# A change to a kernel

A Trainium2 kernel in raw Bass. Each change is traced through the code before it is run; then its result is given, and at the end why.

## The inputs

From the reference program:

~~~python
kernel_name = 'mk_adaln_d1_jaxref_r8_40161d'
_drawn_inputs = setup_inputs
def setup_inputs(seed: int=0):
    np.random.seed(seed)
    _w = jnp.asarray
    def _L0_attn_setup():
        import jax, jax.numpy as jnp
        import numpy as np
        B, L, E, H = (4, 128, 128, 16)
        D = E // H
        SPARSITY = 0.4
        NEG_INF = jnp.float32(-1e+30)
        key = jax.random.key(seed)
        ks = jax.random.split(key, 8)
        s = 0.02
        return {'hidden_states': jax.random.normal(ks[0], (B, L, E), jnp.float32), 'qkv_w': jax.random.normal(ks[1], (3 * E, E), jnp.float32) * s, 'qkv_b': jax.random.normal(ks[2], (3 * E,), jnp.float32) * s, 'r_w1': jax.random.normal(ks[3], (E // 4, E), jnp.float32) * s, 'r_b1': jax.random.normal(ks[4], (E // 4,), jnp.float32) * s, 'r_w2': jax.random.normal(ks[5], (H, E // 4), jnp.float32) * s, 'r_b2': jax.random.normal(ks[6], (H,), jnp.float32) * s}
    _L0_attn_in = _L0_attn_setup()
    def _L0_ffn_setup():
        import jax, jax.numpy as jnp
        import numpy as np
        B, T, D, E = (4, 128, 128, 8)
        HD = 4 * D
        key = jax.random.key(seed)
        k1, k2, k3, k4 = jax.random.split(key, 4)
        std = 0.5 * D ** (-0.5)
        bound = 3.0 ** 0.5 * std
        x = jax.random.normal(k1, (B, T, D), dtype=jnp.float32)
        router_w = jax.random.normal(k2, (E, D), dtype=jnp.float32) * 0.02
        expert_fc = jax.random.uniform(k3, (E, D, HD), dtype=jnp.float32, minval=-bound, maxval=bound)
        expert_proj = jax.random.normal(k4, (E, D, HD), dtype=jnp.float32) * 0.02
        return {'x': x, 'router_w': router_w, 'expert_fc': expert_fc, 'expert_proj': expert_proj}
    _L0_ffn_in = _L0_ffn_setup()
    _L0_c = _w((lambda *s: np.random.randn(*s).astype(np.float32) * 0.05)(1, 128))
    _L0_wmod = _w((lambda *s: np.random.randn(*s).astype(np.float32) * 0.05)(128, 6 * 128) * 128 ** (-0.5))
    _d = {'L0_attn_hidden_states': _L0_attn_in['hidden_states'], 'L0_attn_qkv_w': _L0_attn_in['qkv_w'], 'L0_attn_qkv_b': _L0_attn_in['qkv_b'], 'L0_attn_r_w1': _L0_attn_in['r_w1'], 'L0_attn_r_b1': _L0_attn_in['r_b1'], 'L0_attn_r_w2': _L0_attn_in['r_w2'], 'L0_attn_r_b2': _L0_attn_in['r_b2'], 'L0_ffn_router_w': _L0_ffn_in['router_w'], 'L0_ffn_expert_fc': _L0_ffn_in['expert_fc'], 'L0_ffn_expert_proj': _L0_ffn_in['expert_proj'], 'L0_c': _L0_c, 'L0_wmod': _L0_wmod}
    _x0 = _d['L0_attn_hidden_states']
    _d['L0_attn_hidden_states'] = jax.random.normal(jax.random.fold_in(jax.random.key(seed), 1), (1, 2048, 128), dtype=_x0.dtype)
    del _x0
    return _d
def setup_inputs(seed=0):
    import zlib
    import numpy as np
    out = dict(_drawn_inputs(seed))
    spreads = {}
    factors = {'L0_attn_qkv_w': 8.0,
     'L0_attn_qkv_b': 8.0,
     'L0_attn_r_w1': 8.0,
     'L0_attn_r_b1': 8.0,
     'L0_attn_r_w2': 8.0}
    for name, (base, spread) in spreads.items():
        noise = np.random.default_rng([zlib.crc32(name.encode()), seed]).standard_normal(out[name].shape)
        drawn = base * np.exp(spread * noise) if base else spread * noise
        out[name] = jnp.asarray(drawn.astype(out[name].dtype))
    for name, factor in factors.items():
        out[name] = (out[name] * factor).astype(out[name].dtype)
    return out
~~~

## The kernel

This version passes the check below. Parts that the changes do not touch are left out, as marked.

~~~python
import itertools
from contextlib import ExitStack
import concourse.bass as bass
from concourse import mybir
P = 128
F32 = mybir.dt.float32
BF16 = mybir.dt.bfloat16
FP16 = mybir.dt.float16
I32 = mybir.dt.int32
U32 = mybir.dt.uint32
ALU = mybir.AluOpType
ACT = mybir.ActivationFunctionType
AX = mybir.AxisListType
L = 2048
E = 128
H = 16
D = E // H
KEEP = int(L * 0.4)
NT = L // P
NP = H // 2
# ... lines 21 to 24 left out
BLOCKS = 7
STEPS = 13
# ... lines 27 to 29 left out
PARTS = 3
KROWS = 6 * D
SROWS = KROWS + PARTS
KTCOLS = 7 * P
ROWS = 32
GROUPS = P // ROWS
CODES = GROUPS * BLOCKS
NQ = 4
CHUNK = L // NQ
NCH = NP * NQ
UPC = 16
LEAD = 28
KSTEPS = 7
# ... lines 43 to 48 stand in the diff
    return 2 * s if s < SHARED else 12 if s == SHARED else 2 * (s - SHARED - 1) + 1
def unit_order():
# ... lines 51 to 56 left out
ORDER = unit_order()
NU = len(ORDER)
LAST = [max(u for u in range(NU) if ORDER[u][0] == n) for n in range(NCH)]
# ... lines 60 to 68 left out
RING_USE = ring_table()
RING_AT = {use: pos for pos, use in enumerate(RING_USE)}
NE = 8
HD = 4 * E
# ... lines 73 to 78 stand in the diff
def constants():
    import numpy as np
    p = np.arange(P)
    cols = {}
    cols["ident"] = np.eye(P)
# ... lines 84 to 94 left out
    add = np.zeros((P, NP, STEPS))
    for i in range(NP):
        add[:, i, :6] = 2 * i
        add[:, i, 7:] = 2 * i + 1
        add[:, i, 6] = np.where(p < REM, 2 * i, np.where(p >= GAP, 2 * i + 1, 1 << 20))
    cols["row_add"] = add.reshape(P, -1)
    cols["shift"] = (np.where(p % H % 2 == 0, 0, GAP) - 1.0 - NOT_KEPT)[:, None]
    holds = ((p < REM) | (p >= GAP))
# ... lines 103 to 112 stand in the diff
    cols["steps"] = np.broadcast_to(st.reshape(1, -1), (P, 4 * (ROUNDS + 1)))
    at, n = {}, 0
    for k, v in cols.items():
        at[k] = (n, n + v.shape[1])
# ... lines 117 to 119 left out
def build(nc, x, w_q, w_kv, b_q, b_kv, w_r1, b_r1, w_r2, b_r2, c_col, wmod, w_route, w_fc, w_proj, const, out):
    _, at = constants()
# ... lines 122 to 125 left out
    with ExitStack() as ctx:
        def sb(name, shape, dt=F32):
            return ctx.enter_context(nc.sbuf_tensor(name, shape, dt))
        def ps(name, shape, dt=F32):
            return ctx.enter_context(nc.psum_tensor(name, shape, dt))
        def sem(name):
            return ctx.enter_context(nc.semaphore(name))
        X = sb("X", [P, NT, E])
# ... lines 134 to 148 left out
        ones = sb("ones", [P, P])
# ... lines 150 to 188 left out
        G = sb("G", [P, 2, STEPS, 2 * D])
# ... lines 190 to 192 left out
        VS = sb("VS", [P, 2, STEPS, 32])
        KT = sb("KT", [P, 2, KTCOLS], BF16)
        QS = sb("QS", [P, 2, L], BF16)
# ... lines 196 to 200 left out
        MT = sb("MT", [2 * PARTS * 4, 2, P], BF16)
        PR = sb("PR", [P, KSTEPS, 1024])
        flat = PR[:, :, :].rearrange("p k c -> p (k c)")
        work = flat.rearrange("p (n c) -> p n c", c=CT)
        count_scratch = work[:, 0:3, :]
# ... lines 206 to 211 stand in the diff
        gate = sb("gate", [P, 2, E])
        gsign = sb("gsign", [P, 2, E])
# ... lines 214 to 216 left out
        WROUTE = sb("WROUTE", [P, NE])
        lowerb = sb("lowerb", [P, P], BF16)
# ... lines 219 to 234 stand in the diff
        number16 = sb("number16", [P, NT], FP16)
        in_tile = sb("in_tile", [P, 2, NT, SLOT_TILES], FP16)
        empty = sb("empty", [P, SLOT_TILES])
        owner = sb("owner", [P, SLOT_TILES], I32)
        TE = sb("TE", [P, SLOT_TILES, NE])
# ... lines 240 to 252 left out
        ST = ps("ST", [P, 2, 1024])
        SC = ps("SC", [P, RING, 512])
        OP = ps("OP", [P, 512])
        MP, MI = SC[:, 1, :], SC[:, 2, :]
        def bank(pos):
            return SC[:, pos % RING, :]
        def bank16(pos):
            return SC[:, pos % RING, :].bitcast(BF16)
# ... lines 261 to 267 stand in the diff
            return ST[0:2 * PARTS * 4, (KSTEPS * (n - 1) + 3) % 2, 512:576].bitcast(BF16)
# ... lines 269 to 275 stand in the diff
        ident, same_head, before = cc("ident"), cc("same_head"), cc("before")
        token, row_add, steps = cc("token"), cc("row_add"), cc("steps")
# ... lines 278 to 287 left out
        mt_ready = sem("mt_ready")
        mrow = sem("mrow")
# ... lines 290 to 299 left out
        v_ready = sem("v_ready")
        o_norm = sem("o_norm")
        gathered = sem("gathered")
        k_step = sem("k_step")
        ktr_done = sem("ktr_done")
        prep_ready = sem("prep_ready")
        pv_done = sem("pv_done")
        v_step = sem("v_step")
        rec_ready = sem("rec_ready")
        prepared0 = sem("prepared0")
        gate_ready = sem("gate_ready")
        gated = sem("gated")
# ... lines 312 to 314 left out
        lanes_ready = sem("lanes_ready")
# ... lines 316 to 337 left out
        code_copied = sem("code_copied")
        ktr_odd = sem("ktr_odd")
# ... lines 340 to 345 stand in the diff
        exp_done = sem("exp_done")
        xt2_done = sem("xt2_done")
# ... lines 348 to 378 left out
        tail_step = sem("tail_step")
        xn2_ready = sem("xn2_ready")
        route_done = sem("route_done")
        oh_ready = sem("oh_ready")
# ... lines 383 to 389 left out
        block = ctx.enter_context(nc.Block())
# ... lines 391 to 394 left out
        def _(sp):
            for g in range(4):
                sp.dma_start(X[:, 4 * g:4 * g + 4, :], x_t[:, 4 * g:4 * g + 4, :]).then_inc(x_in[g], 16)
# ... lines 398 to 409 left out
            sp.wait_ge(qparts_out, 16 * PARTS)
            sp.wait_ge(qs_zero, 2)
            def load_q(i):
                for e in range(2):
                    src = q_parts_dram[2 * i + e:2 * i + e + 1, :, :, :].rearrange("h a d l -> (h a d) l")
                    for row, k in ((0, 3), (3, 2), (5, 1)):
                        sp.dma_start(QS[64 * e + D * row:64 * e + D * (row + k), i % 2, :],
                                     src[0:D * k, :]).then_inc([qs_even, qs_odd][i % 2], 16)
# ... lines 418 to 424 stand in the diff
            load_q(0)
            load_q(1)
# ... lines 427 to 431 left out
            for n in range(NCH):
                if n % NQ == 0 and 1 <= n // NQ < NP - 1:
                    sp.wait_ge(st_filled, KSTEPS * n)
# ... lines 435 to 443 left out
            sp.wait_ge(added, 16 * SLOT_TILES)
        @block.gpsimd
        def _(pool):
# ... lines 447 to 449 left out
            nc.gpsimd.memset(VS[:, :, :, :], 0.0).then_inc(pool_step, 1)
# ... lines 451 to 465 left out
            for b in range(2):
# ... lines 467 to 470 left out
                nc.gpsimd.memset(VS[:, b, 0:12:2, D:D + 1], 1.0).then_inc(pool_step, 1)
                pool.wait_ge(pool_step, next_step())
                nc.gpsimd.memset(VS[:, b, 1:12:2, 16 + D:16 + D + 1], 1.0).then_inc(pool_step, 1)
                pool.wait_ge(pool_step, next_step())
                nc.gpsimd.tensor_copy(VS[0:64, b, 12, D:D + 1], holds[0:64, :]).then_inc(pool_step, 1)
                pool.wait_ge(pool_step, next_step())
                nc.gpsimd.tensor_copy(VS[64:128, b, 12, 16 + D:16 + D + 1], holds[64:128, :]).then_inc(pool_step, 1)
                pool.wait_ge(pool_step, next_step())
            nc.gpsimd.tensor_copy(place16[:, :, :], cc("place").rearrange("p (q a) -> p q a", a=1)
                                  .to_broadcast([P, ROWS, NT])).then_inc(place_ready, 1)
# ... lines 481 to 484 left out
            def gathers(i, tiles=range(STEPS), fetched=gathered):
                pool.wait_ge(idx_ready, i + 1)
                if i >= 2:
                    pool.wait_ge(v_ready, i)
                    pool.wait_ge(o_norm, 2 * (i - 2))
                for s in tiles:
                    if i >= 2:
                        pool.wait_ge(exp_done, KSTEPS * GATHER_FROM[i] + 2 * s + 1)
                    pool.indirect_dma_start(
                        G[:, i % 2, slot_of(s), :], None, kv_dram,
                        bass.IndirectOffsetOnAxis(ap=idx[:, i, s:s + 1].bitcast(U32), axis=0),
                        bounds_check=L * H - 1, oob_is_err=False).then_inc(fetched, 16)
# ... lines 497 to 502 stand in the diff
                    return ap.rearrange("p s (a d) -> p s a d", a=1).to_broadcast([P, STEPS, n, D])
                def stack(c, n):
                    return KS[:, b, :, D * c:D * (c + n)].rearrange("p s (a d) -> p s a d", a=n)
                nc.gpsimd.tensor_tensor(G[:, b, :, :], G[:, b, :, :], BG[:, i, :, :], ALU.add).then_inc(k_step, 1)
                pool.wait_ge(k_step, steps_done + 1)
                if i >= 2:
                    pool.wait_ge(ktr_done, i - 1)
                nc.gpsimd.tensor_copy(stack(0, 3), rep(k, 3)).then_inc(k_step, 1)
                pool.wait_ge(k_step, steps_done + 2)
                nc.gpsimd.tensor_tensor(KR[:, b, 0, :, :], k, KS[:, b, :, 0:D], ALU.subtract).then_inc(k_step, 1)
                pool.wait_ge(k_step, steps_done + 3)
                nc.gpsimd.tensor_copy(stack(3, 2), rep(KR[:, b, 0, :, :], 2)).then_inc(k_step, 1)
                pool.wait_ge(k_step, steps_done + 4)
                nc.gpsimd.tensor_tensor(KR[:, b, 1, :, :], KR[:, b, 0, :, :], KS[:, b, :, 3 * D:4 * D],
                                        ALU.subtract).then_inc(k_step, 1)
                pool.wait_ge(k_step, steps_done + 5)
                nc.gpsimd.tensor_copy(stack(5, 1), rep(KR[:, b, 1, :, :], 1)).then_inc(k_step, 1)
                pool.wait_ge(k_step, steps_done + 6)
                nc.gpsimd.tensor_copy(RS[0:64, b, 0:64], KS[0:64, b, 12, :]).then_inc(k_step, 1)
                pool.wait_ge(k_step, steps_done + 7)
# ... lines 523 to 530 stand in the diff
                nc.gpsimd.tensor_copy(VS[:, b, 0:12:2, 0:D], G[:, b, 0:12:2, D:2 * D]).then_inc(v_step, 1)
                pool.wait_ge(v_step, 3 * i + 1)
                nc.gpsimd.tensor_copy(VS[:, b, 1:12:2, 16:16 + D], G[:, b, 1:12:2, D:2 * D]).then_inc(v_step, 1)
                pool.wait_ge(v_step, 3 * i + 2)
                nc.gpsimd.tensor_copy(VS[0:64, b, 12, 0:D], G[0:64, b, 12, D:2 * D]).then_inc(v_step, 1)
                pool.wait_ge(v_step, 3 * i + 3)
                nc.gpsimd.tensor_copy(VS[64:128, b, 12, 16:16 + D], G[64:128, b, 12, D:2 * D])\
                    .then_inc(v_ready, 1)
            def weighted(i):
                pool.wait_ge(rec_ready, i + 1)
                pool.wait_ge(v_ready, min(i + 3, NP))
                for e in range(2):
                    nc.gpsimd.tensor_tensor(AT[:, :, 2 * D * i + D * e:2 * D * i + D * (e + 1)],
                                            OTS[:, i % 2, :, 16 * e:16 * e + D],
                                            REC[:, i % 2, :, e:e + 1].to_broadcast([P, NT, D]), ALU.mult)\
# ... lines 546 to 555 stand in the diff
                pool.wait_ge(idx_mm, i - AHEAD + 1)
                pool.wait_ge(v_ready, i - 1)
                by_code_of = B1[:, i % AHEAD].rearrange("p t e c -> p (t e) c")
                by_tile = B1[:, i % AHEAD].rearrange("p t e c -> p t (e c)")
                shape = [P, NT * 2, CODES]
                nc.gpsimd.tensor_tensor(by_code_of, key_of[:, i, :, :].rearrange("p t (e a) -> p (t e) a", a=1)
                                        .to_broadcast(shape),
                                        cc("code").rearrange("p (h c) -> p h c", h=1).to_broadcast(shape),
                                        ALU.subtract).then_inc(columns_late, 1)
                pool.wait_ge(columns_late, done + 1)
                nc.gpsimd.tensor_scalar(by_code_of, by_code_of, 0.0, None, ALU.is_equal).then_inc(columns_late, 1)
                pool.wait_ge(columns_late, done + 2)
                nc.gpsimd.tensor_tensor(by_tile, by_tile, token.rearrange("p (t c) -> p t c", c=1)
                                        .to_broadcast([P, NT, 2 * CODES]), ALU.mult).then_inc(columns_late, 1)
            def index(i):
                pool.wait_ge(rows_copied, i - AHEAD + 1)
                pool.wait_ge(v_ready, i)
# ... lines 573 to 618 left out
        def _(act):
# ... lines 620 to 653 left out
            def copy_codes(i):
# ... lines 655 to 657 left out
                nc.scalar.activation(by_code[:, i % 2, :], tokens_of(i)[0], ACT.Copy).then_inc(code_copied, 1)
            def copy_rows(i):
# ... lines 660 to 662 left out
                nc.scalar.activation(rows16[:, :], tokens_of(i)[1], ACT.Copy, scale=float(H)).then_inc(rows_copied, 1)
# ... lines 664 to 668 left out
            def copy_mt(n):
                act.wait_ge(mtr_done, n + 1)
                if n >= 2:
                    act.wait_ge(mrow, 32 * (n - 1))
                nc.scalar.activation(MT[:, n % 2, :], turned_m(n), ACT.Copy).then_inc(mt_ready, 1)
            def copy_kt(i):
                act.wait_ge(ktr_done, i)
                nc.scalar.activation(KT[:, i % 2, :], bank16(RING_AT["turn", i])[:, 0:KTCOLS], ACT.Copy)\
                    .then_inc(kt_ready, 1)
# ... lines 678 to 685 stand in the diff
                if i >= 2:
                    act.wait_ge(o_norm, 2 * (i - 1))
                nc.scalar.activation(OTS[:, i % 2, 4 * c:4 * c + 4, :].rearrange("p t c -> p (t c)"), turned_o(n),
                                     ACT.Copy).then_inc(ot_ready, 1)
            def weights(n, k, weighed):
                act.wait_ge(st_filled, KSTEPS * n + k + 1)
                if n >= 1:
                    act.wait_ge(pv_done, 4 * (n - 1) + weighed)
                cols = 512 if k == 3 else 1024
# ... lines 695 to 706 stand in the diff
                if n >= 1:
                    act.wait_ge(otr_done, n)
                if n + 1 < NCH:
# ... lines 710 to 716 left out
                weights(n, 4, 3)
# ... lines 718 to 723 stand in the diff
                nc.scalar.activation(H2T[:, 512 * g:512 * g + 512], ST[:, g // 2, 512 * (g % 2):512 * (g % 2) + 512],
# ... lines 725 to 740 left out
            def squared_relu(n):
# ... lines 742 to 745 left out
                nc.scalar.activation(RL[:, b, :], SC[:, b, :], ACT.Relu).then_inc(relu_done, 1)
# ... lines 747 to 755 left out
        def _(dve):
# ... lines 757 to 840 left out
            T = candidate[:, ROUNDS, 0:1]
# ... lines 842 to 913 left out
            def prep(tiles, count, landed, first, done):
                dve.wait_ge(landed, 16 * count)
                def rep(ap, n):
                    return ap.rearrange("p s (a d) -> p s a d", a=1).to_broadcast([P, count, n, D])
                def stack(c, n):
                    return KS[:, 0, tiles, D * c:D * (c + n)].rearrange("p s (a d) -> p s a d", a=n)
                k, k1, k2 = G[:, 0, tiles, 0:D], KR[:, 0, 0, tiles, :], KR[:, 0, 1, tiles, :]
                v.tensor_tensor(G[:, 0, tiles, :], G[:, 0, tiles, :], BG[:, 0, tiles, :], ALU.add).then_inc(k_first, 1)
                dve.wait_ge(k_first, first + 1)
                v.tensor_copy(stack(0, 3), rep(k, 3)).then_inc(k_first, 1)
                dve.wait_ge(k_first, first + 2)
                v.tensor_tensor(k1, k, KS[:, 0, tiles, 0:D], ALU.subtract).then_inc(k_first, 1)
                dve.wait_ge(k_first, first + 3)
                v.tensor_copy(stack(3, 2), rep(k1, 2)).then_inc(k_first, 1)
                dve.wait_ge(k_first, first + 4)
                v.tensor_tensor(k2, k1, KS[:, 0, tiles, 3 * D:4 * D], ALU.subtract).then_inc(k_first, 1)
                dve.wait_ge(k_first, first + 5)
                v.tensor_copy(stack(5, 1), rep(k2, 1)).then_inc(done, 1)
# ... lines 932 to 945 left out
            def split_max(n, step):
                part = NMB.rearrange("p (e a t w) -> p e a t w", e=2, a=PARTS, w=2)[:, :, :, :, 1]
                if step == 0:
                    dve.wait_ge(s_reduced, LAST[n] + 1)
                    if n >= 1:
                        dve.wait_ge(mtr_done, n)
                    v.tensor_reduce(NM[:, :, 0, :], tile_max[:, n % 2, :].rearrange("p (t e f) -> p e t f", e=2, f=2),
                                    AX.X, ALU.max, negate=True).then_inc(m_chain, 1)
                elif step == 1:
                    dve.wait_ge(m_chain, 2 * n + 1)
                    v.tensor_tensor(NM[:, :, 1, :], NM[:, :, 0, :], part[:, :, 0, :], ALU.subtract).then_inc(m_chain, 1)
                else:
                    dve.wait_ge(m_chain, 2 * n + 2)
                    v.tensor_tensor(NM[:, :, 2, :], NM[:, :, 1, :], part[:, :, 1, :], ALU.subtract).then_inc(m_split, 1)
# ... lines 960 to 963 left out
                v.reciprocal(REC[:, i % 2, :, :], OTS[:, i % 2, :, D::16]).then_inc(rec_ready, 1)
# ... lines 965 to 976 stand in the diff
                if n in LIST_BESIDE:
                    onehot(LIST_BESIDE[n])
                units(min(first + 3, NU), min(first + 10, NU))
# ... lines 980 to 982 left out
                if n == NCH - 2:
                    for step in range(PARTS):
                        split_max(NCH - 1, step)
            early_heads, last_heads = slice(0, E - 2 * D), slice(E - 2 * D, E)
            dve.wait_ge(gated, 4)
# ... lines 988 to 994 stand in the diff
                ts = slice(4 * g, 4 * g + 4)
                dve.wait_ge(ot_ready, NCH - NQ + g + 1)
                v.reciprocal(REC[:, 1, ts, :], OTS[:, 1, ts, D::16]).then_inc(tail_step, 1)
                dve.wait_ge(tail_step, next_tail())
                for e in range(2):
                    c0 = E - 2 * D + D * e
                    v.tensor_tensor(AT[:, ts, c0:c0 + D], OTS[:, 1, ts, 16 * e:16 * e + D],
                                    REC[:, 1, ts, e:e + 1].to_broadcast([P, 4, D]), ALU.mult).then_inc(tail_step, 1)
                    last = next_tail()
                dve.wait_ge(tail_step, last)
                v.tensor_tensor(GAT[:, ts, last_heads], AT[:, ts, last_heads],
                                gate[:, 0:1, last_heads].to_broadcast([P, 4, 2 * D]), ALU.mult).then_inc(tail_step, 1)
                dve.wait_ge(tail_step, next_tail())
# ... lines 1008 to 1031 left out
            def bc(ap):
                return ap.rearrange("p (t a) -> p t a", a=1).to_broadcast([P, NT, NE])
            LG = OP[:, 0:NT * NE]
            v.tensor_reduce(LM[:, 0, :], te(LG), AX.X, ALU.max).then_inc(tail_dve, 1)
            dve.wait_ge(tail_dve, 1)
            v.tensor_tensor(te(LE[:, 0, :]), te(LG), bc(LM[:, 0, :]), ALU.subtract).then_inc(tail_dve, 1)
            dve.wait_ge(exp2_done, 1)
            v.tensor_reduce(LM[:, 1, :], te(LE[:, 1, :]), AX.X, ALU.add).then_inc(tail_step, 1)
            dve.wait_ge(tail_step, next_tail())
            v.reciprocal(LM[:, 2, :], LM[:, 1, :]).then_inc(tail_step, 1)
            dve.wait_ge(tail_step, next_tail())
            v.tensor_tensor(te(LE[:, 2, :]), te(LE[:, 1, :]), bc(LM[:, 2, :]), ALU.mult).then_inc(tail_step, 1)
            dve.wait_ge(tail_step, next_tail())
            v.tensor_reduce(LM[:, 3, :], te(LE[:, 2, :]), AX.X, ALU.max).then_inc(tail_step, 1)
            dve.wait_ge(tail_step, next_tail())
            v.tensor_tensor(te(LE[:, 3, :]), te(LE[:, 2, :]), bc(LM[:, 3, :]), ALU.is_equal).then_inc(tail_step, 1)
            dve.wait_ge(tail_step, next_tail())
            expert = cc("expert").rearrange("p (e t) -> p t e", e=NE)
            v.tensor_tensor(te(LE[:, 4, :]), te(LE[:, 3, :]), expert, ALU.mult).then_inc(tail_step, 1)
# ... lines 1051 to 1122 stand in the diff
            v.tensor_reduce(TEF[:, :], TE[:, :, :], AX.X, ALU.add).then_inc(tail_step, 1)
            dve.wait_ge(tail_step, next_tail())
            v.tensor_scalar(TEI[:, 0:SLOT_TILES], TEF[:, :], NE - 1.0, None, ALU.min).then_inc(tile_ready, 1)
            dve.wait_ge(owner_done, 1)
            v.tensor_scalar(empty[:, :], OWNER, 0.0, NOBODY, ALU.is_equal, ALU.mult).then_inc(tail_step, 1)
            dve.wait_ge(tail_step, next_tail())
            v.scalar_tensor_tensor(owner[:, :], OWNER, -1.0, empty[:, :], ALU.add, ALU.add).then_inc(owner_ready, 1)
# ... lines 1130 to 1144 left out
            def result(n):
                dve.wait_ge(down_done, n + 1)
                v.tensor_tensor(YS[:, n, :], ST[:, n % 2, 0:E], gate[:, 1, :], ALU.mult).then_inc(y_gated, 1)
# ... lines 1148 to 1162 left out
        def _(pe):
            mm = nc.tensor.matmul
# ... lines 1165 to 1187 left out
            def kv(n):
                if n >= 2:
                    pe.wait_ge(kv_ready, n - 1)
                to = [OP[:, :], MI][n % 2]
# ... lines 1192 to 1250 left out
            def ring(use):
# ... lines 1252 to 1256 left out
                kind, number = RING_USE[pos - RING]
# ... lines 1258 to 1262 left out
            def score_unit(u):
                n, qt, f, e = ORDER[u]
                i, c = n // NQ, n % NQ
                if c == 0 and i >= 1 and ORDER[u - 1][0] == n - 1:
                    pe.wait_ge([qs_even, qs_odd][i % 2], 96 * (i // 2 + 1))
                    pe.wait_ge(kt_ready, i)
                to = ring(("unit", u))
                rows = slice(64 * e, 64 * e + KROWS)
                q = QS[rows, i % 2, CHUNK * c + P * qt:CHUNK * c + P * (qt + 1)]
                if f == 0:
                    last = mm(to[:, 0:410], q, KT[rows, i % 2, 0:410], start=True, stop=True)
                elif e == 0:
                    last = mm(to[:, 0:409], q, KT[rows, i % 2, 410:KEEP], start=True, stop=True)
                else:
                    mm(to[:, 0:358], q, KT[rows, i % 2, 410:768], start=True, stop=True)
                    last = mm(to[:, 358:409], q, KT[rows, i % 2, 768 + GAP:KTCOLS], start=True, stop=True)
                last.then_inc(s_filled, 1)
            def turn_k(i):
                to = bank16(RING_AT["turn", i])
                pe.wait_ge(prep_ready, i)
                ring(("turn", i))
                for k in range(6):
                    nc.tensor.transpose(to[:, P * k:P * k + P], KS[:, i % 2, 2 * k:2 * k + 2, :].rearrange("p s c -> p (s c)"),
                                        identb[:, :])
                nc.tensor.transpose(to[:, 6 * P:7 * P], RS[:, i % 2, :], identb[:, :]).then_inc(ktr_done, 1)
# ... lines 1288 to 1300 stand in the diff
                if first:
                    if at_step >= 2:
                        pe.wait_ge(exp_done, at_step - 1)
# ... lines 1304 to 1309 left out
                    if k == 5 and n + 1 < NCH:
                        pe.wait_ge(mt_ready, n + 2)
                    if n == 0 and k == 1:
                        pe.wait_ge(mt_ready, 1)
# ... lines 1314 to 1319 left out
            def weigh(n, steps_, first=False):
                i = n // NQ
                pe.wait_ge(exp_done, KSTEPS * n + max(steps_) + 1)
                if first:
                    pe.wait_ge(v_ready, i + 1)
                    if n >= 1:
                        pe.wait_ge(o_copied, n)
# ... lines 1327 to 1332 left out
            def weigh_shared(n):
                i = n // NQ
                pe.wait_ge(exp_done, KSTEPS * n + 4)
# ... lines 1336 to 1339 left out
            pe.wait_ge(prepared0, 1)
            for k in range(6):
                nc.tensor.transpose(SC[0:64, 1, :].bitcast(BF16)[:, P * k:P * k + P], KS[:, 0, 2 * k, :], identb[:, :])
            nc.tensor.transpose(SC[0:64, 1, :].bitcast(BF16)[:, 6 * P:7 * P], RS[:, 0, 0:64], identb[:, :])\
# ... lines 1344 to 1362 stand in the diff
                def unit():
                    if units:
                        score_unit(units.pop(0))
                pe.wait_ge(mrow, 32 * (n + 1))
                for k in range(KSTEPS):
                    e = 1 - ORDER[units[0]][3] if units else 0
# ... lines 1369 to 1388 stand in the diff
                        if n >= 1:
                            weigh(n - 1, (5, 6))
# ... lines 1391 to 1396 stand in the diff
                    if k == 5:
                        weigh_shared(n)
                weigh(n, (2, 4))
# ... lines 1400 to 1406 stand in the diff
                    last = mm(OP[:, NE * t:NE * t + NE], H2T[:, P * t:P * t + P], WROUTE[:, :], start=True, stop=True)
                last.then_inc(route_done, 1)
# ... lines 1409 to 1417 left out
            pe.wait_ge(oh_ready, 1)
            mm(OP[:, 0:P], lowerb[:, :], OHB[:, :], start=True, stop=True)
            mm(OP[:, P:2 * P], onesb[:, :], OHB[:, :], start=True, stop=True).then_inc(rank_done, 1)
            for t in range(NT):
                pe.wait_ge(lanes_ready, 2 + t // 8)
                last = mm(SC[:, 2, 0:SLOT_TILES], at_lane[:, t, :], in_tile[:, 1, t, :], start=(t == 0), stop=(t == NT - 1))
            last.then_inc(owner_done, 1)
            def turn_rows(n):
# ... lines 1426 to 1428 left out
                nc.tensor.transpose(ST[:, n % 2, 512:512 + P], HS[:, n % NT, 0:E], ident).then_inc(hst_done, 1)
# ... lines 1430 to 1466 left out
def kernel(**inputs):
# ... lines 1468 to 1474 left out
    arrays = {
# ... lines 1476 to 1481 left out
        "b_r1": np.tile(g["L0_attn_r_b1"], 4).reshape(P, 1),
        "w_r2": np.tile(g["L0_attn_r_w2"].T, (4, 1)),
        "b_r2": np.tile(g["L0_attn_r_b2"], CHUNKS).reshape(P, 1),
# ... lines 1485 to 1499 left out
~~~

## The check

Each version is built for the chip and then run in the instruction-level simulator with its race detector on. The run must end, and the outputs must be finite and agree with the reference within bounds. A version can fail by a data race, a semaphore race, a deadlock, NaN or inf, wrong values, a read of memory that it has not written, or a refusal by the build. The simulator fills memory that was never written with NaN and refuses most reads of bytes that still belong to an earlier tile. The race detector takes semaphore waits and drains, with what follows from them, as order. Queue order serves between TensorE's matmuls and transposes, except in the row-tile case below; on another engine it does not order a compute instruction's write after an earlier compute instruction's read, whatever the distance. It also counts as data races, when nothing orders them, two engines on one PSUM bank and 32-partition quadrant, reads included; two matmuls from different row tiles of one tiling mode into one bank and quadrant; and two Pool instructions in which different Q7 cores both read or both write the same 16 partitions, the cores being counted from each operand's start partition. A wait on an engine's compute instruction covers its earlier compute instructions. Most reads of SBUF or PSUM bytes last written under another tensor's name are refused, padding included.

## Change 1, to the kernel above

~~~diff
--- before.py
+++ after.py
@@ -43,6 +43,8 @@
 RING = 3
 GATHER_FROM = [0, 0, 0] + [NQ * (i - 2) + 1 for i in range(3, NP)]
 TURN_AFTER = 7
+VALUES_AFTER = 4
+ODD_AFTER, ODD_TURN_AFTER = 7, 9
 AHEAD = 5
 LIST_BESIDE = {NQ * (i - 3) + 3: i for i in range(AHEAD, NP)}
 def slot_of(s):
@@ -73,6 +75,7 @@
 SLOT_TILES = NT + NE - 1
 FETCH = 8
 NOBODY = float(1 << 20)
+OFFSET = (1 << 23) // P
 ROUNDS = 11
 CHUNKS = 8
 CT = L // CHUNKS
@@ -103,10 +106,11 @@
     cols["holds"] = holds[:, None]
     cols["sum_groups"] = (p[:, None] % 32 == np.arange(32)[None, :])
     cols["number"] = P * np.arange(NT)[None, :] + p[:, None] + 1
+    cols["block"] = np.broadcast_to(P * np.arange(SLOT_TILES), (P, SLOT_TILES))
     cols["lane"] = np.broadcast_to(np.arange(P), (P, P))
     cols["lower"] = (p[:, None] < p[None, :])
     cols["expert"] = np.broadcast_to(np.repeat(np.arange(NE), NT) - NE, (P, NE * NT))
-    cols["slot_tile"] = np.broadcast_to(np.repeat(np.arange(SLOT_TILES), NE), (P, SLOT_TILES * NE))
+    cols["slot_tile"] = np.broadcast_to(np.repeat(OFFSET + np.arange(SLOT_TILES), NE), (P, SLOT_TILES * NE))
     st = np.zeros((ROUNDS + 1, 4))
     for r in range(ROUNDS):
         st[r] = np.arange(4) * (2.0 ** -4) * 4.0 ** -r
@@ -206,6 +210,7 @@
         SG, SE, W1, W2, W3, W4, W5 = [work[:, 3 + n, :] for n in range(7)]
         place_int, lo_int, key_int = [work[:, 10 + n, :].bitcast(I32) for n in range(3)]
         OS = sb("OS", [P, 512])
+        SUMS = sb("SUMS", [P, P])
         OTS = sb("OTS", [P, 2, NT, 32])
         REC = sb("REC", [P, 2, NT, 2])
         AT = XN
@@ -219,16 +224,14 @@
         onesb = sb("onesb", [P, P], BF16)
         LM = sb("LM", [P, 4, NT])
         LE = sb("LE", [P, 6, P])
-        OH = sb("OH", [P, NE, NT])
         OHB = sb("OHB", [P, NE * NT], BF16)
-        TOT = sb("TOT", [P, NE, NT])
         CUM = sb("CUM", [P, 1 + NE * NT])
         EN = sb("EN", [P, 6, NE])
-        ENI = sb("ENI", [P, 2, NE], I32)
         SLB = sb("SLB", [P, NE, NT])
         SLC = sb("SLC", [P, NE, NT])
         slotF = sb("slotF", [P, NT])
-        slot_int = sb("slot_int", [P, 3, NT], I32)
+        full = sb("full", [P, NE, NT])
+        lane_int = sb("lane_int", [P, NT], I32)
         slot16 = sb("slot16", [P, 2, NT], FP16)
         lane16 = sb("lane16", [P, P], FP16)
         tile16 = sb("tile16", [P, SLOT_TILES], FP16)
@@ -261,7 +264,7 @@
         def tokens_of(i):
             if i >= AHEAD:
                 n = NQ * (i - 3) + 3
-                return (ST[0:2 * CODES, (KSTEPS * n + 3) % 2, 768:768 + 2 * ROWS],
+                return (ST[0:2 * CODES, (KSTEPS * n + 3) % 2, 832:832 + 2 * ROWS],
                         ST[:, (KSTEPS * (n + 1) + 3) % 2, 896:896 + STEPS])
             return SC[0:2 * CODES, [0, 2][i % 2], 0:2 * ROWS], [OP[:, 0:STEPS], ST[:, 0, 0:STEPS]][i % 2]
         def turned_m(n):
@@ -269,7 +272,11 @@
         def turned_o(n):
             if n == NCH - 1:
                 return SC[:, 0, 0:P]
-            return ST[:, (KSTEPS * (n + 1) + 3) % 2, 640:640 + P]
+            return ST[:, (KSTEPS * (n + 1) + 3) % 2, 704:704 + P]
+        def summed(n):
+            if n == NCH - 1:
+                return SC[:, 1, 0:P]
+            return ST[:, (KSTEPS * (n + 1) + 3) % 2, 576:576 + P]
         def cc(name):
             a, b = at[name]
             return C[:, a:b]
@@ -340,6 +347,8 @@
         kt_odd = sem("kt_odd")
         mtr_done = sem("mtr_done")
         kt_ready = sem("kt_ready")
+        sum_done = sem("sum_done")
+        sum_copied = sem("sum_copied")
         otr_done = sem("otr_done")
         o_copied = sem("o_copied")
         ot_ready = sem("ot_ready")
@@ -418,7 +427,7 @@
             def m_rows(n):
                 c = n % NQ
                 sp.wait_ge(mt_ready, n + 1)
-                for e in range(2):
+                for e in range(2 if n else 1):
                     dst = QS[64 * e + KROWS:64 * e + SROWS, n // NQ % 2, CHUNK * c:CHUNK * (c + 1)]
                     sp.dma_start(dst.rearrange("a (t q) -> a t q", q=P), MT[12 * e:12 * e + 12, n % 2, :])\
                         .then_inc(mrow, 16)
@@ -497,6 +506,7 @@
             def prep(i):
                 b = i % 2
                 pool.wait_ge(gathered, 16 * (STEPS * i))
+                pool.wait_ge(v_ready, i)
                 steps_done = 7 * (i - 1)
                 k = G[:, b, :, 0:D]
                 def rep(ap, n):
@@ -523,8 +533,8 @@
                 nc.gpsimd.tensor_copy(RS[64:128, b, 64:128], KS[64:128, b, 12, :]).then_inc(prep_ready, 1)
             def prep_v(i):
                 b = i % 2
-                pool.wait_ge(prep_ready, max(i, 1))
                 if i >= 1:
+                    pool.wait_ge(prep_ready, i)
                     pool.wait_ge(v_ready, i)
                 if i >= 2:
                     pool.wait_ge(pv_done, 4 * NQ * (i - 1))
@@ -546,10 +556,11 @@
                         .then_inc(o_norm, 1)
             gathers(0, range(EARLY), gathered_early)
             gathers(0, range(EARLY, STEPS), gathered_late)
-            gathers(1)
-            prep(1)
+            gathers(1, range(VALUES_AFTER))
             pool.wait_ge(prepared0, 2)
             prep_v(0)
+            gathers(1, range(VALUES_AFTER, STEPS))
+            prep(1)
             prep_v(1)
             def columns(i):
                 done = 3 * (i - AHEAD)
@@ -678,8 +689,13 @@
             def copy_o(n):
                 act.wait_ge(pv_done, 4 * (n + 1))
                 if n >= 1:
+                    act.wait_ge(sum_done, n)
+                nc.scalar.activation(OS[:, :], OP[:, :], ACT.Copy).then_inc(o_copied, 1)
+            def copy_sum(n):
+                act.wait_ge(sum_done, n + 1)
+                if n >= 1:
                     act.wait_ge(otr_done, n)
-                nc.scalar.activation(OS[:, :], OP[:, :], ACT.Copy).then_inc(o_copied, 1)
+                nc.scalar.activation(SUMS[:, :], summed(n), ACT.Copy).then_inc(sum_copied, 1)
             def copy_ot(n):
                 i, c = n // NQ, n % NQ
                 act.wait_ge(otr_done, n + 1)
@@ -695,12 +711,17 @@
                 nc.scalar.activation(PR[:, k, 0:cols], ST[:, (KSTEPS * n + k) % 2, 0:cols], ACT.Exp,
                                      scale=float(D) ** -0.5).then_inc(exp_done, 1)
             copy_mt(0)
+            act.wait_ge(mt_ready, 1)
+            act.dma_start(QS[64 + KROWS:64 + SROWS, 0, 0:CHUNK].rearrange("a (t q) -> a t q", q=P), MT[12:24, 0, :])\
+                .then_inc(mrow, 16)
             for n in range(NCH):
                 weights(n, 0, 1)
                 weights(n, 1, 1)
                 if n >= 1:
                     copy_o(n - 1)
                 weights(n, 2, 3)
+                if n >= 1:
+                    copy_sum(n - 1)
                 if n % NQ == 1 and n // NQ + 1 < NP:
                     copy_kt(n // NQ + 1)
                 weights(n, 3, 2)
@@ -718,6 +739,7 @@
                 weights(n, 5, 4)
                 weights(n, 6, 4)
             copy_o(NCH - 1)
+            copy_sum(NCH - 1)
             copy_ot(NCH - 1)
             def turned2(g):
                 act.wait_ge(xt2_done, g + 1)
@@ -965,12 +987,15 @@
             def units(first, last):
                 for u in range(first, last):
                     maximum(u)
-                    for n in range(NCH):
+                    if u == LAST[0]:
+                        for step in range(PARTS):
+                            split_max(0, step)
+                    for n in range(1, NCH):
                         if 0 <= u - LAST[n] - 1 < PARTS:
                             split_max(n, u - LAST[n] - 1)
-            units(0, 11)
+            units(0, ODD_AFTER)
             prep(slice(1, 12, 2), STEPS - EARLY, gathered_late, 7, prepared0)
-            units(11, LEAD)
+            units(ODD_AFTER, LEAD)
             for n in range(NCH):
                 first = LEAD + UPC * n
                 units(min(first, NU), min(first + 3, NU))
@@ -988,7 +1013,7 @@
             v.tensor_tensor(X2[:, :, early_heads], GAT[:, :, early_heads], X[:, :, early_heads], ALU.add)\
                 .then_inc(x2_ready, 1)
             next_tail = itertools.count(1).__next__
-            for to, name in ((lane16, "lane"), (number16, "number"), (tile16, "code")):
+            for to, name in ((lane16, "lane"), (number16, "number"), (tile16, "block")):
                 v.tensor_copy(to[:, :], cc(name)[:, 0:to.shape[1]]).then_inc(tail_step, 1)
                 dve.wait_ge(tail_step, next_tail())
             def last_pair(g):
@@ -1051,72 +1076,70 @@
             dve.wait_ge(tail_step, next_tail())
             v.tensor_reduce(slotF[:, :], te(LE[:, 4, :]), AX.X, ALU.min).then_inc(tail_step, 1)
             dve.wait_ge(tail_step, next_tail())
-            v.tensor_tensor(OH[:, :, :].rearrange("p e t -> p t e"), expert, bc(slotF[:, :]), ALU.is_equal)\
-                .then_inc(tail_step, 1)
-            dve.wait_ge(tail_step, next_tail())
-            v.tensor_copy(OHB[:, :], OH[:, :, :].rearrange("p e t -> p (e t)")).then_inc(oh_ready, 1)
+            one_of = OHB[:, :].rearrange("p (e t) -> p e t", t=NT)
+            v.tensor_tensor(one_of.rearrange("p e t -> p t e"), expert, bc(slotF[:, :]), ALU.is_equal)\
+                .then_inc(oh_ready, 1)
             dve.wait_ge(rank_done, 1)
             RANK = OP[:, 0:P]
             OWNER = SC[:, 2, 0:SLOT_TILES]
-            v.tensor_copy(TOT[:, :, :].rearrange("p e t -> p (e t)"), OP[:, P:2 * P]).then_inc(tail_step, 1)
-            dve.wait_ge(tail_step, next_tail())
-            v.tensor_tensor_scan(CUM[:, 1:], ones[:, 0:NE * NT], TOT[:, :, :].rearrange("p e t -> p (e t)"), 0.0,
-                                 ALU.mult, ALU.add).then_inc(tail_step, 1)
-            dve.wait_ge(tail_step, next_tail())
             ends = CUM[:, NT::NT]
             starts = CUM[:, 0:NE * NT:NT]
+            v.tensor_tensor_scan(CUM[:, 1:], ones[:, 0:NE * NT], OP[:, P:2 * P], 0.0, ALU.mult, ALU.add)\
+                .then_inc(tail_step, 1)
+            dve.wait_ge(tail_step, next_tail())
             v.tensor_tensor(EN[:, 0, :], ends, starts, ALU.subtract).then_inc(tail_step, 1)
-            dve.wait_ge(tail_step, next_tail())
-            v.tensor_scalar(EN[:, 1, :], EN[:, 0, :], P - 1.0, None, ALU.add).then_inc(tail_step, 1)
-            dve.wait_ge(tail_step, next_tail())
-            v.tensor_copy(ENI[:, 0, :], EN[:, 1, :]).then_inc(tail_step, 1)
-            dve.wait_ge(tail_step, next_tail())
-            v.tensor_single_scalar(ENI[:, 1, :], ENI[:, 0, :], 7, ALU.logical_shift_right).then_inc(tail_step, 1)
-            dve.wait_ge(tail_step, next_tail())
-            v.tensor_copy(EN[:, 2, :], ENI[:, 1, :]).then_inc(tail_step, 1)
-            dve.wait_ge(tail_step, next_tail())
-            v.tensor_tensor_scan(EN[:, 3, :], ones[:, 0:NE], EN[:, 2, :], 0.0, ALU.mult, ALU.add)\
+            v.tensor_tensor(SLB[:, :, :].rearrange("p e t -> p (e t)"), CUM[:, 0:NE * NT], RANK, ALU.add)\
                 .then_inc(tail_step, 1)
             dve.wait_ge(tail_step, next_tail())
-            v.tensor_tensor(EN[:, 4, :], EN[:, 3, :], EN[:, 2, :], ALU.subtract).then_inc(tail_step, 1)
-            dve.wait_ge(tail_step, next_tail())
-            v.scalar_tensor_tensor(EN[:, 5, :], EN[:, 4, :], float(P), starts, ALU.mult, ALU.subtract)\
+            next_tail()
+            v.tensor_tensor(full[:, :, :], EN[:, 0, :].rearrange("p (e a) -> p e a", a=1).to_broadcast([P, NE, NT]),
+                            cc("block")[:, 0:NT].rearrange("p (a k) -> p a k", a=1).to_broadcast([P, NE, NT]),
+                            ALU.is_gt).then_inc(tail_step, 1)
+            dve.wait_ge(tail_step, next_tail())
+            v.tensor_reduce(EN[:, 2, :], full[:, :, :], AX.X, ALU.add).then_inc(tail_step, 1)
+            dve.wait_ge(tail_step, next_tail())
+            v.tensor_tensor_scan(EN[:, 3, :], ones[:, 0:NE], EN[:, 2, :], float(OFFSET), ALU.mult, ALU.add)\
                 .then_inc(tail_step, 1)
-            dve.wait_ge(tail_step, next_tail())
-            v.tensor_tensor(SLB[:, :, :].rearrange("p e t -> p (e t)"), CUM[:, 0:NE * NT], RANK, ALU.add)\
+            v.scalar_tensor_tensor(EN[:, 4, :], EN[:, 2, :], -float(P), starts, ALU.mult, ALU.subtract)\
+                .then_inc(tail_step, 1)
+            next_tail()
+            dve.wait_ge(tail_step, next_tail())
+            v.scalar_tensor_tensor(EN[:, 5, :], EN[:, 3, :], float(P), EN[:, 4, :], ALU.mult, ALU.add)\
                 .then_inc(tail_step, 1)
             dve.wait_ge(tail_step, next_tail())
             v.tensor_tensor(SLC[:, :, :], SLB[:, :, :],
                             EN[:, 5, :].rearrange("p (e a) -> p e a", a=1).to_broadcast([P, NE, NT]), ALU.add)\
                 .then_inc(tail_step, 1)
             dve.wait_ge(tail_step, next_tail())
-            v.tensor_tensor(SLB[:, :, :], SLC[:, :, :], OH[:, :, :], ALU.mult).then_inc(tail_step, 1)
+            v.tensor_tensor(SLB[:, :, :], SLC[:, :, :], one_of, ALU.mult).then_inc(tail_step, 1)
             dve.wait_ge(tail_step, next_tail())
             v.tensor_reduce(slotF[:, :], SLB[:, :, :].rearrange("p e t -> p t e"), AX.X, ALU.add)\
                 .then_inc(tail_step, 1)
             dve.wait_ge(tail_step, next_tail())
-            v.tensor_copy(slot_int[:, 0, :], slotF[:, :]).then_inc(tail_step, 1)
-            dve.wait_ge(tail_step, next_tail())
-            v.tensor_single_scalar(slot_int[:, 1, :], slot_int[:, 0, :], P - 1, ALU.bitwise_and).then_inc(tail_step, 1)
-            dve.wait_ge(tail_step, next_tail())
-            v.tensor_single_scalar(slot_int[:, 2, :], slot_int[:, 0, :], 7, ALU.logical_shift_right).then_inc(tail_step, 1)
-            dve.wait_ge(tail_step, next_tail())
-            v.tensor_copy(slot16[:, :, :], slot_int[:, 1:3, :]).then_inc(tail_step, 1)
-            dve.wait_ge(tail_step, next_tail())
-            v.tensor_tensor(in_tile[:, 0, :, :], tile16[:, :].rearrange("p (a s) -> p a s", a=1)
-                            .to_broadcast([P, NT, SLOT_TILES]),
-                            slot16[:, 1, :].rearrange("p (t a) -> p t a", a=1).to_broadcast([P, NT, SLOT_TILES]),
-                            ALU.is_equal).then_inc(tail_step, 1)
-            dve.wait_ge(tail_step, next_tail())
-            v.tensor_tensor(in_tile[:, 1, :, :], in_tile[:, 0, :, :],
-                            number16[:, :].rearrange("p (t a) -> p t a", a=1).to_broadcast([P, NT, SLOT_TILES]),
-                            ALU.mult).then_inc(lanes_ready, 1)
-            for half in range(2):
+            v.tensor_single_scalar(lane_int[:, :], slotF[:, :].bitcast(I32), P - 1, ALU.bitwise_and)\
+                .then_inc(tail_step, 1)
+            dve.wait_ge(tail_step, next_tail())
+            v.tensor_copy(slot16[:, 0, :], lane_int[:, :]).then_inc(tail_step, 1)
+            v.scalar_tensor_tensor(slot16[:, 1, :], slotF[:, :], -float(P * OFFSET), lane_int[:, :], ALU.add,
+                                   ALU.subtract).then_inc(tail_step, 1)
+            dve.wait_ge(tail_step, next_tail())
+            def lanes(half):
                 ts = slice(8 * half, 8 * half + 8)
                 v.tensor_tensor(at_lane[:, ts, :], lane16[:, :].rearrange("p (a q) -> p a q", a=1)
                                 .to_broadcast([P, 8, P]),
                                 slot16[:, 0, ts].rearrange("p (t a) -> p t a", a=1).to_broadcast([P, 8, P]),
                                 ALU.is_equal).then_inc(lanes_ready, 1)
+            lanes(0)
+            dve.wait_ge(tail_step, next_tail())
+            v.tensor_tensor(in_tile[:, 0, :, :], tile16[:, :].rearrange("p (a s) -> p a s", a=1)
+                            .to_broadcast([P, NT, SLOT_TILES]),
+                            slot16[:, 1, :].rearrange("p (t a) -> p t a", a=1).to_broadcast([P, NT, SLOT_TILES]),
+                            ALU.is_equal).then_inc(tail_step, 1)
+            dve.wait_ge(tail_step, next_tail())
+            v.tensor_tensor(in_tile[:, 1, :, :], in_tile[:, 0, :, :],
+                            number16[:, :].rearrange("p (t a) -> p t a", a=1).to_broadcast([P, NT, SLOT_TILES]),
+                            ALU.mult).then_inc(lanes_ready, 1)
+            lanes(1)
             v.tensor_tensor(TE[:, :, :], cc("slot_tile").rearrange("p (s e) -> p s e", e=NE),
                             EN[:, 3:4, :].to_broadcast([P, SLOT_TILES, NE]), ALU.is_ge).then_inc(tail_step, 1)
             dve.wait_ge(tail_step, next_tail())
@@ -1288,13 +1311,17 @@
             def turn_m(n):
                 pe.wait_ge(m_split, n + 1)
                 nc.tensor.transpose(turned_m(n), NMB[:, 1::2], identb[:, :]).then_inc(mtr_done, 1)
-            def turn_o(n, tiles):
+            def sum_groups(n):
                 pe.wait_ge(o_copied, n + 1)
-                for t in tiles:
-                    last = mm(turned_o(n)[:, 32 * t:32 * t + 32], OS[:, P * t:P * t + P], cc("sum_groups"),
+                if n + 1 < NCH:
+                    pe.wait_ge(exp_done, KSTEPS * (n + 1) + 2)
+                for t in range(4):
+                    last = mm(summed(n)[32 * t:32 * t + 32, :], cc("sum_groups"), OS[:, P * t:P * t + P],
                               start=True, stop=True)
-                if tiles[-1] == 3:
-                    last.then_inc(otr_done, 1)
+                last.then_inc(sum_done, 1)
+            def turn_o(n):
+                pe.wait_ge(sum_copied, n + 1)
+                nc.tensor.transpose(turned_o(n), SUMS[:, :], ident).then_inc(otr_done, 1)
             def scores(n, k, e, first):
                 i, c = n // NQ, n % NQ
                 at_step = KSTEPS * n + k
@@ -1344,19 +1371,21 @@
                 .then_inc(ktr_even, 1)
             pe.wait_ge(kt_even, 1)
             pe.wait_ge(qs_even, 96)
-            for u in range(12):
+            for u in range(ODD_TURN_AFTER):
                 score_unit(u)
             pe.wait_ge(prepared0, 2)
             for k in range(6):
                 nc.tensor.transpose(OP[64:128, :].bitcast(BF16)[:, P * k:P * k + P], KS[:, 0, 2 * k + 1, :], identb[:, :])
             nc.tensor.transpose(OP[64:128, :].bitcast(BF16)[:, 6 * P:7 * P], RS[:, 0, 64:128], identb[:, :])\
                 .then_inc(ktr_odd, 1)
+            for u in range(ODD_TURN_AFTER, 12):
+                score_unit(u)
             pe.wait_ge(kt_odd, 1)
-            for u in range(12, LAST[0] + 5):
+            for u in range(12, LAST[0] + 3):
                 score_unit(u)
             pe.wait_ge(q_ready, 4 * PARTS)
             turn_m(0)
-            for u in range(LAST[0] + 5, LEAD):
+            for u in range(LAST[0] + 3, LEAD):
                 score_unit(u)
             for n in range(NCH):
                 units = [u for u in range(LEAD + UPC * n, LEAD + UPC * n + UPC) if u < NU]
@@ -1369,20 +1398,21 @@
                     if k == 3:
                         scores(n, k, 0, True)
                         unit()
-                        if n >= 1:
-                            turn_o(n - 1, (0, 1))
                         unit()
-                        if n >= 1:
-                            turn_o(n - 1, (2, 3))
                         if n in LIST_BESIDE:
+                            pe.wait_ge(sum_copied, n)
                             index_mm(LIST_BESIDE[n])
                         if n - 1 in LIST_BESIDE:
+                            pe.wait_ge(sum_copied, n)
                             row_to_partition(LIST_BESIDE[n - 1])
-                        if n + 1 < NCH:
-                            turn_m(n + 1)
                         continue
                     scores(n, k, e, True)
                     unit()
+                    if k == 4:
+                        if n >= 1:
+                            turn_o(n - 1)
+                        if n + 1 < NCH:
+                            turn_m(n + 1)
                     scores(n, k, 1 - e, False)
                     unit()
                     if k == 1:
@@ -1391,6 +1421,8 @@
                         unit()
                     if k == 2 and n % NQ == 1 and n // NQ + 1 < NP:
                         turn_k(n // NQ + 1)
+                    if k == 2 and n >= 1:
+                        sum_groups(n - 1)
                     if k == 4:
                         weigh(n, (0, 1), first=True)
                         unit()
@@ -1400,7 +1432,8 @@
                 unit()
                 assert not units
             weigh(NCH - 1, (5, 6))
-            turn_o(NCH - 1, (0, 1, 2, 3))
+            sum_groups(NCH - 1)
+            turn_o(NCH - 1)
             def route(g):
                 pe.wait_ge(h2_ready, g + 1)
                 for t in range(4 * g, 4 * g + 4):
~~~

### Trace

1. Hunks in order.
- Constants VALUES_AFTER=4, ODD_AFTER=7, ODD_TURN_AFTER=9, OFFSET=65536; constant column "block"; "slot_tile" gains OFFSET.
- SUMS, full, lane_int added; OH, TOT, ENI, slot_int removed.
- ST upper bank columns: tokens 832:896, turned_o 704:832, summed 576:704; the last chunk sums into SC[:,1].
- Semaphores sum_done, sum_copied.
- m_rows(0) issues one DMA; ACT issues the other, both on mrow.
- Pool: v_ready wait in prep, prep_v(0) placed inside gathers(1).
- ACT: copy_o waits sum_done; copy_sum new.
- DVE: split_max(0) earlier, odd prep after unit 7, routing tail rewritten.
- PE: sum_groups, turn_o as a transpose, odd K turn after unit 9, turn_o and turn_m moved to k==4.

2. ST layout. Columns 512:1024 of ST[:,b] form one bank. turned_m 512:576, summed 576:704, turned_o 704:832, tokens 832:896, rows 896:909: disjoint. The fp32 transpose writes fp32 from SUMS [128,128]. sum_groups writes column tiles at partitions 0, 32, 64, 96, each its own quadrant. sum_groups(m) gives out[32t+j, q]; the transpose gives [q, 32t+j], the layout copy_ot expects.

3. Parity in chunk n. summed(n-1), turned_o(n-1) and turned_m(n+1) use b=(7n+3)%2, the buffer of steps 1, 3, 5. Does sum_groups(n-1), after step 2, meet exp of step 1, which reads 1024 columns of b? It waits `exp_done, KSTEPS*(n+1)+2` with argument n-1, so 7n+2: step 1 is read. For n=1 that is 9; closed.

4. copy_sum(n-1) reads the upper bank on ACT while PE runs step 3. `cols = 512 if k == 3` indicates step 3 fills only the lower bank; its matmul lines are left out. index_mm and row_to_partition write the upper bank and wait `sum_copied, n`. turn_o(n-1) waits sum_copied n, and turn_m(n+1) follows it in the PE queue; n=0 has no copy_sum. OS is rewritten after `sum_done, n`; SUMS after `otr_done, n`.

5. ACT at step 3: `act.wait_ge(otr_done, n)` is printed after weights(n,3), then copy_mt(n+1) with `mtr_done, n+2`. Cycle? PE at k==4 runs scores(n,4,first), which waits exp_done 7n+3 (step 2), then one unit, turn_o, turn_m. None needs exp of step 4, so ACT is released. Step 5 overwrites b after `mt_ready, n+2` and exp_done 7n+4.

6. Does copy_ot(n-1) read turned_o while turn_m(n+1) writes the same bank, partitions 0:24? otr_done fires before turn_m. Safe only if copy_ot and the token copies sit after copy_mt's mtr_done wait, and before step 5. Lines 710 to 716 are left out. In the earlier version turn_o also preceded turn_m in the same bank, so the order of signals to ACT is unchanged. index_mm results precede turn_o as well, so copy_codes sees a new later writer, turn_o; the printed otr_done wait stands ahead of those hidden copies and covers it. For n=31 there is no turn_m, and copy_ot(30) waits otr_done 31. Step 5 of n=31 has no mt_ready wait in either version; its guard is unprinted.

7. Last chunk. sum_groups(31) writes SC[:,1], turn_o(31) writes SC[:,0]. SC[:,1] last held a ring unit read by DVE maximum. NU=512; units end in chunk 30 (28+16·30=508). turn_m(31) waited m_split 32, which follows s_reduced LAST[31]+1, so all maxima are covered. copy_sum(31) waits sum_done 32.

8. mrow. For n=0, SP gives 16 and ACT 16; PE waits `mrow, 32*(n+1)` = 32. Can m_rows(1) fill the count? It waits mt_ready 2, from copy_mt(1), after turn_m(1), which now sits at k==4 of chunk 0, after PE's wait for 32. The ACT DMA waits `mt_ready, 1`. It writes QS rows 112:115; qs_zero and load_q rows 64:112 are separate or earlier: turn_m(0) follows PE's `qs_even, 96`, and SP issued load_q after `qs_zero, 2`. Total for copy_mt(2)'s wait of 32 holds.

9. Pool. prep_v(0) waits prepared0 2 and gives v_ready 1, v_step 3. prep(1) waits gathered 16·13=208 from 4+9 gathers; intermediate values are not waited on. Deadlock? prepared0 2 comes from DVE after units 0..6 and gathered_late, issued earlier by Pool. Units 0..8 are within the 12 that ran before the odd turn. With ring 3, PE unit 8 needs maximum(5), done before the DVE prep; PE unit 9 follows prepared0 2. Closed. The `v_ready, i` wait in prep(1) orders its reads of G partitions against prep_v(0)'s Pool work; prep_v(0) loses only a prep_ready wait that concerned buffer 1. For i≥2, prep_v(i-1) must precede prep(i); gathers(i) already waits v_ready i.

10. Odd turn writes OP[64:128] while units 9..11 use SC; different banks. The reader waits ktr_odd. Earlier OP readers (VectorE's `index`) feed idx_ready for gathers(0..), unprinted in part; prepared0 2 still guards as before.

11. split_max(0) runs all three steps right after maximum(LAST[0]), waiting `s_reduced, LAST[0]+1` on its own engine. PE issues units to LAST[0]+2, needing maximum(LAST[0]-1), then turn_m(0). No cycle. m_chain reaches 2, m_split 1.

12. Tail counting, with count c before the scan. Scan c+1, waited. Subtract c+2, SLB c+3; wait c+2, skip c+3. full reads EN[0], gives c+4, waited, which covers SLB. Reduce c+5 waited. Scan c+6, EN[4] c+7; skip, wait c+7. EN5, SLC, SLB, slotF, lane_int each waited; the SLB rewrite follows the wait on SLC. Copy d+1, stt d+2; wait d+1; lanes(0) reads slot16[:,0]; wait d+2; in_tile0 d+3. slotF's rewrite follows waits past its is_equal reader via rank_done. Every value is met by one engine in order.

13. lanes_ready: lanes(0)=1, in_tile=2, lanes(1)=3. PE waits 2 for t<8 and 3 after: correct. The scan and SLB add each take one PSUM input, after rank_done.

14. Arithmetic. full counts k in 0..15 with count>128k, which is ceil(count/128) up to 2048. EN3=65536+inclusive tiles. EN5=128·EN3−128·tiles−starts = 2^23+128·first−starts. This may drop under 2^23 but is an integer below 2^24, exact. The selected slot is 2^23+slot, so its low 7 mantissa bits are the lane. The reduce adds zeros. slot−lane is a multiple of 128 up to 2816, exact in fp16, matching tile16 from "block" (23 columns). TE compares OFFSET+s with EN3: consistent. The int32 second input with fp32 first is converted by the fp32 ALU; whether the builder accepts the mix, the Trainium skill does not say. Space falls overall: SUMS and full add 1 KiB, OH, TOT and others leave.

15. Weighing. No printed line gives a certain fault. The riskiest new access is sum_groups writing the upper ST bank beside ACT, closed by `exp_done, KSTEPS*(n+1)+2` and `sum_copied, n`. The residual risk is a PSUM bank race from unprinted ACT ordering around turn_o and turn_m, then a builder refusal in the tail. The forecast is a pass.

Verdict before the run: it passes the check (chance of passing: 66 in 100).

### Result

The version failed with a data race.

~~~text
RaceCondition: Serialization hazard (Pool instruction with Q7 core 4 reading SBUF partitions 64-79 then Pool instruction with Q7 core 0 reading SBUF partitions 64-79): the earlier instruction completes at semaphore $124 >= 64 and engine Pool has only waited for $124 >= 0 when the current instruction issues; two Q7 cores both reading, or both writing, the same 16 SBUF partitions at the same time can corrupt data and hang the Pool engine (seen on trn2 hardware). Make the Pool engine wait for the earlier instruction's completion before it issues the current one.
Earlier instruction:
I-360 :  PL DMACopy out=[dt.float32@G_set+304:[[416, 128], [1, 16]]] in=[dt.float32@kv_dram_set:[[16, 32768], [1, 16]], dt.uint32@idx_set+16:[[104, 128], [1, 1]], R[Pool_val_32767_358]] queue=qPoolDynamic mode=Copy oob_is_err=False cce_op=AluOpType.bypass single_packet=False ant_dge_precooked=False  update:S[gathered]+=16
Current instruction:
I-368 :  PL TensorCopy wait:S[v_step]>=3 out=[dt.float32@VS_set+53648:[[832, 64], [1, 8]]] in=[dt.float32@G_set+26824:[[416, 64], [1, 8]]]  update:S[v_ready]++1
~~~

## Trying a fix

I-360 is the fourth gather of `gathers(1, range(VALUES_AFTER))`: index column 13+3 gives `idx_set+16`, and its completion brings `gathered` ($124) to 4·16 = 64. It reads 128 index partitions, so Q7 core 4 reads 64-79. I-368 is the last copy of `prep_v(0)`; its operand starts at partition 64, so core 0 reads 64-79. Its waits, `prepared0` and `v_step`, say nothing of `gathered`. The change set this off by moving `prep_v(0)` between the gathers; previously `prep(1)` waited 208 first. Step 9 considered only the missing `prep_ready` wait. The mirror slip follows: the other nine gathers issue without waiting for that copy's `v_ready`, and `prep(1)` waits too late. The repair needs both waits, at the interleaving itself; later chunks already wait for `v_ready`.

~~~diff
--- before.py
+++ after.py
@@ -559,5 +559,7 @@
             gathers(1, range(VALUES_AFTER))
             pool.wait_ge(prepared0, 2)
+            pool.wait_ge(gathered, 16 * VALUES_AFTER)
             prep_v(0)
+            pool.wait_ge(v_ready, 1)
             gathers(1, range(VALUES_AFTER, STEPS))
             prep(1)
~~~

Only four gathers have raised `gathered` when Pool waits for 64, so the count is exact; the other nine increments are ordered after that wait and `prep(1)` still reaches 208. `v_ready` 1 comes from the copy just issued, so neither wait can deadlock. No space changes. The main risk is a second fault that this one hid: PSUM order around `turn_o`, `turn_m` and unprinted ACT lines, or a refusal of the mixed dtypes in the tail. Chance of passing: 72 in 100.

The patched version passed the check.

The run confirms both waits together; neither was tested alone, so the need for `v_ready` 1 rests on the code, and the patched version was not run on a chip. They cure the fault and keep the interleaving, but no copy of `prep_v(0)` now overlaps the gathers. The wait for 64 could stand before the fourth copy. "Step 9 considered only" is false: it also weighed `v_ready, i` and 208.

## Why change 1 failed

The rule comes from the check and the message: two different Q7 cores must not both read, or both write, the same 16 partitions unordered, whatever the tensors. It holds in both directions. In the passing kernel all of `gathers(1)` stood ahead of `prep_v(0)`, and from `i = 2` on (`i` numbers pairs of heads, which the try calls chunks) `gathers(i)` waits `v_ready, i`, so these lines let no gather overtake an unfinished copy. The message says harm on a chip was seen on trn2.

The trace in hindsight. Step 9 visited the place and closed it wrongly: "prep_v(0) loses only a prep_ready wait that concerned buffer 1." It took different buffers of `G` to mean no conflict, while the rule goes by partitions and cores, not bytes. The removed `pool.wait_ge(prep_ready, max(i, 1))` also implied `gathered` at 208.

The step even noted "intermediate values are not waited on" without asking which gathers were in flight during `prep_v(0)`. The printed `idx[:, i, s:s + 1]` from partition 0, the copy from `G[64:128, ...]` and the stated rule would have shown it.

Its `v_ready, i` wait in `prep(1)` comes after `gathers(1, range(VALUES_AFTER, STEPS))`, so it could not order those gathers behind the copy.

Step 15's "No printed line gives a certain fault" is false. Its residual risks, the ST bank order and the tail operands, raised nothing in the run of the patched version, whose lines there are those of the change. The counts of steps 12 and 13 hold. In step 14, "This may drop under 2^23" is false but harmless: 128·first rounds each earlier expert's count up to whole tiles, so it is at least `starts`.

To carry over. When Pool instructions are reordered, list every Pool instruction still in flight, indirect DMAs and their index reads included, at each operand that starts at a partition other than 0. Where different Q7 cores would both read or both write the same 16 partitions, find the completion wait between the two instructions, in both directions.
